# A change to a kernel

A Trainium2 kernel in Tile for eight cores. Each change is traced through the code before it is run; then its result is given, and at the end why.

## The inputs

From the reference program:

~~~python
kernel_name = 'mk_prb_d1_jaxref_r4_f7141c'
~~~

The reference program's inputs, by name, type and shape, before any split over the cores:

~~~text
L0_attn_input_tensor: bfloat16 [8, 512, 256]
L0_attn_ln_gamma: bfloat16 [256]
L0_attn_ln_beta: bfloat16 [256]
L0_attn_W_in: bfloat16 [256, 1160]
L0_attn_b_in: bfloat16 [1160]
L0_attn_A_log: bfloat16 [8]
L0_attn_D_skip: bfloat16 [8]
L0_attn_dt_bias: bfloat16 [8]
L0_attn_W_out: bfloat16 [512, 256]
L0_attn_b_out: bfloat16 [256]
L0_ffn_Wq: bfloat16 [256, 256]
L0_ffn_bq: bfloat16 [256]
L0_ffn_Wk: bfloat16 [256, 256]
L0_ffn_bk: bfloat16 [256]
L0_ffn_Wv: bfloat16 [256, 256]
L0_ffn_bv: bfloat16 [256]
L0_ffn_Wo: bfloat16 [256, 256]
L0_ffn_bo: bfloat16 [256]
L0_ffn_router_w: bfloat16 [256, 1]
L0_ffn_router_b: bfloat16 [1]
L0_ffn_W1: bfloat16 [4, 256, 1024]
L0_ffn_b1: bfloat16 [4, 1024]
L0_ffn_W2: bfloat16 [4, 1024, 256]
L0_ffn_b2: bfloat16 [4, 256]
L0_ffn_ln1_g: bfloat16 [256]
L0_ffn_ln1_b: bfloat16 [256]
L0_ffn_ln2_g: bfloat16 [256]
L0_ffn_ln2_b: bfloat16 [256]
~~~

## The kernel

This version passes the check below. Parts that the changes do not touch are left out, as marked.

~~~python
from concourse import bass, mybir
from concourse.bass import MemoryType
from concourse.libnrt import PhysicalAddress, physical_to_logical_core_id
from concourse.replica_groups import get_dma_mask_from_physical
BF = mybir.dt.bfloat16
F32 = mybir.dt.float32
F16 = mybir.dt.float16
I32 = mybir.dt.int32
ACT = mybir.ActivationFunctionType
OP = mybir.AluOpType
AX = mybir.AxisListType
EPS = 1e-5
def input_shard_spec():
    return {"L0_attn_input_tensor": (("core_a", "core_b", "hbm"), None, None)}
def bc(ap, dim, n):
    s = list(ap.shape)
    return ap.unsqueeze(dim).broadcast_to(s[:dim] + [n] + s[dim:])
def to_rank0(arm):
    rank = arm.logical % 8
    chip = arm.pa.phys - arm.pa.phys % 8
    (dst,) = [c for c in range(chip, chip + 8) if physical_to_logical_core_id(c, arm.node_id_4) == arm.logical - rank]
    pa = PhysicalAddress.from_phys(dst, node_id=arm.node_id_4)
    return rank, pa, (0xFFFF if rank == 0 else get_dma_mask_from_physical(arm.pa.phys, dst))
def kernel(tc, ins, outs):
    nc = tc.nc
    V, S, T, G = nc.vector, nc.scalar, nc.tensor, nc.gpsimd
    A = {k[8:]: v for k, v in ins.items() if k.startswith("L0_attn_")}
    F = {k[7:]: v for k, v in ins.items() if k.startswith("L0_ffn_")}
# ... lines 29 to 32 left out
    with es:
        cst = es.enter_context(tc.tile_pool(name="cst", bufs=1))
        sm = es.enter_context(tc.tile_pool(name="sm", bufs=2))
        hp = es.enter_context(tc.tile_pool(name="hp", bufs=2))
        es_m = contextlib.ExitStack()
        es_a = contextlib.ExitStack()
        pha = es_a.enter_context(tc.tile_pool(name="pha", bufs=1))
        wk = es_a.enter_context(tc.tile_pool(name="wk", bufs=2))
        def ct(shape, dt, name):
            return cst.tile(shape, dt, name=name, tag=name)
        def at(shape, dt, name):
            return pha.tile(shape, dt, name=name, tag=name)
        one_bf = ct([128, 128], BF, "one_bf")
        V.memset(one_bf[:], 1.0)
        ident = ct([128, 128], BF, "ident")
        G.affine_select(out=ident[:], in_=one_bf[:], pattern=[[-1, 128]], compare_op=OP.is_equal, fill=0.0, base=0, channel_multiplier=1)
        x_sb = ct([128, 4, 256], BF, "x_sb")
        def load_w(name, src, eng, kd, n):
            t = (at if name in ("win", "wq", "wkk", "wv", "wout") else ct)([128, kd, n], BF, name)
            eng.dma_start(out=t[:], in_=src.rearrange("(k p) n -> p k n", p=128))
            return t
        vr = ct([16, 128], BF, "vr")
        def row(r, src, n):
            nc.sync.dma_start(out=vr[r:r + n, :], in_=src.rearrange("(r c) -> r c", c=128))
        def bcast(name, src, n):
            t = ct([128, n], BF, name)
            nc.sync.dma_start(out=t[:], in_=bc(src, 0, 128))
            return t
        for tb in range(4):
            (nc.sync if tb % 2 == 0 else nc.scalar).dma_start(out=x_sb[:, tb, :], in_=x_in[0, tb * 128:(tb + 1) * 128, :])
        wq = load_w("wq", F["Wq"][:, :], nc.scalar, 2, 256)
        wkk = load_w("wkk", F["Wk"][:, :], nc.scalar, 2, 256)
        row(0, A["ln_gamma"][:], 2)
        row(2, A["ln_beta"][:], 2)
        row(6, F["bq"][:], 2)
        row(8, F["bk"][:], 2)
        row(10, F["bv"][:], 2)
        win = at([128, 2, 1160], BF, "win")
        nc.sync.dma_start(out=win[:, :, 1024:1160], in_=A["W_in"][:, 1024:1160].rearrange("(k p) n -> p k n", p=128))
        row(4, A["b_in"][1024:1152], 1)
        nc.sync.dma_start(out=vr[5:6, 0:64], in_=A["b_in"][1088:1152].unsqueeze(0))
        nc.sync.dma_start(out=vr[5:6, 64:128], in_=A["b_in"][1024:1088].unsqueeze(0))
        dtb_b = bcast("dtb_b", A["dt_bias"][:], 8)
        binc_b = bcast("binc_b", A["b_in"][1024:1160], 136)
        alog_b = bcast("alog_b", A["A_log"][:], 8)
        vr2 = ct([32, 128], BF, "vr2")
        wv = load_w("wv", F["Wv"][:, :], nc.sync, 2, 256)
        nc.sync.dma_start(out=win[:, :, 512:1024], in_=A["W_in"][:, 512:1024].rearrange("(k p) n -> p k n", p=128))
        dsk_b = bcast("dsk_b", A["D_skip"][:], 8)
        bin_b = bcast("bin_b", A["b_in"][512:1024], 512)
        brow = ct([128, 1024], BF, "brow")
        G.memset(brow[:], 0.0)
        nc.sync.dma_start(out=brow[0:1, 0:512], in_=A["b_in"][0:512].unsqueeze(0))
        nc.sync.dma_start(out=win[:, :, 0:512], in_=A["W_in"][:, 0:512].rearrange("(k p) n -> p k n", p=128))
        wo = load_w("wo", F["Wo"][:, :], nc.sync, 2, 256)
        wout = load_w("wout", A["W_out"][:, :], nc.sync, 4, 256)
        nc.sync.dma_start(out=brow[0:1, 512:768], in_=F["bo"][:].unsqueeze(0))
        nc.sync.dma_start(out=brow[0:1, 768:1024], in_=A["b_out"][:].unsqueeze(0))
        nc.sync.dma_start(out=brow[1:2, 768:1024], in_=F["ln2_b"][:].unsqueeze(0))
        g1_b = bcast("g1_b", F["ln1_g"][:], 256)
        b1l_b = bcast("b1l_b", F["ln1_b"][:], 256)
# ... lines 94 to 102 left out
        for e in range(4):
            nc.sync.dma_start(out=w1[:, e], in_=F["W1"][e].rearrange("(k p) n -> p k n", p=128))
            nc.sync.dma_start(out=w2[:, e], in_=F["W2"][e].rearrange("(k p) n -> p k n", p=128))
        S.preload_act_table_set("natural_log_exp_and_others")
        one_h = ct([128, 128], F16, "one_h")
        G.memset(one_h[:], 1.0)
        ident_h = ct([128, 128], F16, "ident_h")
        G.affine_select(out=ident_h[:], in_=one_h[:], pattern=[[-1, 128]], compare_op=OP.is_equal, fill=0.0, base=0, channel_multiplier=1)
        row0 = ct([128, 128], BF, "row0")
        G.affine_select(out=row0[:], in_=one_bf[:], pattern=[[0, 128]], compare_op=OP.is_ge, fill=0.0, base=0, channel_multiplier=-1)
        row1 = ct([128, 128], BF, "row1")
        G.affine_select(out=row1[:], in_=one_bf[:], pattern=[[0, 128]], compare_op=OP.is_ge, fill=0.0, base=1, channel_multiplier=-1)
        tri_bf = ct([128, 128], BF, "tri_bf")
        G.affine_select(out=tri_bf[:], in_=one_bf[:], pattern=[[1, 128]], compare_op=OP.is_ge, fill=0.0, base=0, channel_multiplier=-1)
        tri_h = ct([128, 128], F16, "tri_h")
        G.affine_select(out=tri_h[:], in_=one_h[:], pattern=[[1, 128]], compare_op=OP.is_ge, fill=0.0, base=0, channel_multiplier=-1)
        u_h = ct([128, 128], F16, "u_h")
        G.affine_select(out=u_h[:], in_=one_h[:], pattern=[[-1, 128]], compare_op=OP.is_gt, fill=0.0, base=0, channel_multiplier=1)
        hm = ct([128, 8], F32, "hm")
        V.memset(hm[:], 1.0)
        G.affine_select(out=hm[:], in_=hm[:], pattern=[[-16, 8]], compare_op=OP.is_ge, fill=0.0, base=0, channel_multiplier=1)
        G.affine_select(out=hm[:], in_=hm[:], pattern=[[16, 8]], compare_op=OP.is_ge, fill=0.0, base=15, channel_multiplier=-1)
        hmx = ct([128, 2], F32, "hmx")
        V.tensor_reduce(out=hmx[:], in_=hm[:].rearrange("p (i j) -> p j i", j=2), axis=AX.X, op=OP.add)
        nhalf = ct([128, 8], F32, "nhalf")
        V.memset(nhalf[:], -0.5)
        def ln_stats(src, name, n):
            st = ct([128, n, 6], F32, name + "st")
            mv = ct([128, n, 2], F32, name + "mv")
            for i in range(n):
                V.bn_stats(out=st[:, i, :], in_=src(i))
            for i in range(n):
                V.bn_aggr(out=mv[:, i, :], in_=st[:, i, :])
            return mv
        psA = es_a.enter_context(tc.tile_pool(name="psA", bufs=3, space=MemoryType.PSUM))
        psS = es_a.enter_context(tc.tile_pool(name="psS", bufs=2, space=MemoryType.PSUM))
        psO = es_a.enter_context(tc.tile_pool(name="psO", bufs=1, space=MemoryType.PSUM))
        def pA(dt=F32, n=512):
            return psA.tile([128, n], dt, name="pA", tag="pA")
        def warm(n):
            wm = pA()
            for i in range(n):
                T.matmul(wm[:, 0:128], lhsT=one_bf[:], rhs=one_bf[:], start=True, stop=True)
        warm(44)
        mv = ln_stats(lambda i: x_sb[:, i, :], "x", 4)
        rs = ct([128, 8], F32, "rs")
        ve = ct([128, 8], F32, "ve")
        V.tensor_scalar(out=ve[:, 0:4], in0=mv[:, :, 1], scalar1=EPS, scalar2=None, op0=OP.add)
        V.scalar_tensor_tensor(out=ve[:, 4:8], in0=ve[:, 0:4], scalar=EPS, in1=mv[:, :, 1], op0=OP.mult, op1=OP.add)
        S.activation(out=ve[:], in_=ve[:], func=ACT.Ln)
        S.activation(out=rs[:], in_=ve[:], func=ACT.Exp, scale=-0.5)
        xn = ct([128, 4, 256], F32, "xn")
        xnb = at([128, 4, 256], BF, "xnb")
        nmb = at([128, 4, 256], BF, "nmb")
        for i in range(4):
            V.tensor_scalar(out=xnb[:, i, :], in0=x_sb[:, i, :], scalar1=mv[:, i, 0:1], scalar2=rs[:, i:i + 1], op0=OP.subtract, op1=OP.mult)
        es_m.enter_context(tc.manual_schedule(engines={mybir.EngineType.PE, mybir.EngineType.Activation}))
        xT = at([128, 2, 512], BF, "xT")
        uT = at([128, 2, 512], BF, "uT")
        for kd in range(2):
            pt = pA(BF, 1024)
            for tb in range(4):
                T.transpose(pt[:, tb * 128:(tb + 1) * 128], xnb[:, tb, kd * 128:(kd + 1) * 128], ident[:])
            if kd == 0:
                S.copy(out=xT[:, kd, :], in_=pt[:, 0:512])
            else:
                V.tensor_copy(out=xT[:, kd, :], in_=pt[:, 0:512])
        vc = ct([128, 16], F32, "vc")
        pt = pA(BF, 1024)
        T.transpose(pt[:, 0:12], vr[0:12, :], ident[0:12, 0:12])
        V.tensor_copy(out=vc[:, 0:12], in_=pt[:, 0:12])
        b1c = ct([128, 32], F32, "b1c")
        def do_b1c():
            pt = pA(BF, 1024)
            T.transpose(pt[:, 0:32], vr2[:], ident[0:32, 0:32])
            V.tensor_copy(out=b1c[:], in_=pt[:, 0:32])
        bq4 = ct([128, 2], F32, "bq4")
        V.tensor_scalar(out=bq4[:], in0=vc[:, 6:8], scalar1=0.25, scalar2=None, op0=OP.mult)
        qT = at([128, 2, 512], BF, "qT")
        kz = at([128, 2, 2, 512], BF, "kz")
        kT = at([128, 2, 512], BF, "kT")
        vaug = at([128, 4, 16, 17], BF, "vaug")
        G.memset(vaug[:, :, :, 16:17], 1.0)
        def proj_fm(w, m):
            p = pA()
            for kd in range(2):
                T.matmul(p[:], lhsT=w[:, kd, m * 128:(m + 1) * 128], rhs=xT[:, kd, :], start=(kd == 0), stop=(kd == 1))
            return p
        def do_q(m):
            p = proj_fm(wq, m)
            S.activation(out=qT[:, m, :], in_=p[:], func=ACT.Identity, bias=bq4[:, m:m + 1], scale=0.25)
        def do_k(m):
            p = proj_fm(wkk, m)
            V.tensor_scalar(out=kT[:, m, :], in0=p[:], scalar1=vc[:, 8 + m:9 + m], scalar2=None, op0=OP.add)
            for j in range(2):
                V.tensor_scalar(out=kz[:, j, m, :], in0=kT[:, m, :], scalar1=hmx[:, j:j + 1], scalar2=None, op0=OP.mult)
        def do_v(kb):
            p = pA()
            for kd in range(2):
                T.matmul(p[:, 0:256], lhsT=xT[:, kd, kb * 128:(kb + 1) * 128], rhs=wv[:, kd, :], start=(kd == 0), stop=(kd == 1))
            src = p[:, 0:256].rearrange("p (h d) -> p h d", d=16)
            if kb % 2 == 0:
                S.copy(out=vaug[:, kb, :, 0:16], in_=src)
            else:
                V.tensor_copy(out=vaug[:, kb, :, 0:16], in_=src)
        for i in range(4):
            V.tensor_scalar(out=nmb[:, i, :], in0=x_sb[:, i, :], scalar1=mv[:, i, 0:1], scalar2=rs[:, 4 + i:5 + i], op0=OP.subtract, op1=OP.mult)
        def do_uT():
            for kd in range(2):
                pt = pA(BF, 1024)
                for tb in range(4):
                    T.transpose(pt[:, tb * 128:(tb + 1) * 128], nmb[:, tb, kd * 128:(kd + 1) * 128], ident[:])
                if kd == 0:
                    V.tensor_scalar(out=uT[:, kd, :], in0=pt[:, 0:512], scalar1=vc[:, kd:kd + 1], scalar2=vc[:, 2 + kd:3 + kd], op0=OP.mult, op1=OP.add)
                else:
                    S.activation(out=uT[:, kd, :], in_=pt[:, 0:512], func=ACT.Identity, scale=vc[:, kd:kd + 1], bias=vc[:, 2 + kd:3 + kd])
        for i in range(4):
            G.tensor_scalar(out=xn[:, i, :], in0=x_sb[:, i, :], scalar1=mv[:, i, 0:1], scalar2=rs[:, i:i + 1], op0=OP.subtract, op1=OP.mult)
        btm = at([128, 4, 128], BF, "btm")
        G.memset(btm[:, :, 64:128], 0.0)
        dtp = ct([128, 4, 8], F32, "dtp")
        dbias = ct([128, 8], F32, "dbias")
        V.tensor_tensor(out=dbias[:], in0=binc_b[:, 128:136], in1=dtb_b[:], op=OP.add)
        dI = at([128, 8, 128], BF, "dI")
        G.tensor_tensor(out=dI[:], in0=bc(ident[:], 1, 8), in1=bc(dsk_b[:], 2, 128), op=OP.mult)
        aneg = ct([128, 8], F32, "aneg")
# ... lines 229 to 234 left out
        dtt = ct([128, 4, 8], F32, "dtt")
        dec = ct([128, 3, 4, 8], F32, "dec")
        def do_dt():
            for tb in range(4):
                p = pA()
                for kd in range(2):
                    T.matmul(p[:, 0:136], lhsT=uT[:, kd, tb * 128:(tb + 1) * 128], rhs=win[:, kd, 1024:1160], start=(kd == 0), stop=(kd == 1))
                V.tensor_tensor(out=dtp[:, tb, :], in0=p[:, 128:136], in1=dbias[:], op=OP.add)
                V.tensor_tensor(out=btm[:, tb, 0:64], in0=p[:, 0:64], in1=binc_b[:, 0:64], op=OP.add)
            V.scalar_tensor_tensor(out=dab[:], in0=dtf, scalar=-1.0, in1=dtf, op0=OP.mult, op1=OP.min)
            S.activation(out=dab[:], in_=dab[:], func=ACT.Exp)
            S.activation(out=dab[:], in_=dab[:], func=ACT.Ln, bias=1.0)
            V.scalar_tensor_tensor(out=dtv[:].rearrange("p a b -> p (a b)"), in0=dtf, scalar=0.0, in1=dab[:], op0=OP.max, op1=OP.add)
            V.tensor_tensor(out=dtt[:], in0=dtv[:], in1=bc(aneg[:], 1, 4), op=OP.mult)
            V.tensor_scalar(out=dta[:], in0=dtt[:], scalar1=-1.0, scalar2=-60000.0, op0=OP.mult, op1=OP.max)
            V.tensor_scalar(out=ldt[:], in0=dtv[:], scalar1=1e-30, scalar2=None, op0=OP.max)
            S.activation(out=lnd[:], in_=ldt[:], func=ACT.Ln)
            S.preload_act_table_set("exp_and_others")
        def do_dec():
            pd = pA()
            dflat = dta[:].rearrange("p a b -> p (a b)")
            T.matmul(pd[:, 0:32], lhsT=tri_h[:], rhs=dflat, start=True, stop=True)
            T.matmul(pd[:, 32:64], lhsT=u_h[:], rhs=dflat, start=True, stop=True)
            T.matmul(pd[:, 64:96], lhsT=one_h[:], rhs=dflat, start=True, stop=True)
            S.activation(out=dec[:].rearrange("p a b c -> p (a b c)"), in_=pd[:, 0:96], func=ACT.Exp)
        attn = ct([128, 4, 256], BF, "attn")
# ... lines 261 to 265 left out
        l1 = ct([128, 4, 2], F32, "l1")
        rs1 = ct([128, 4], F32, "rs1")
        def ln1_t(tb, ps, on_act):
            pt = ps(BF, 1024)
            for kd in range(2):
                T.transpose(pt[:, kd * 128:(kd + 1) * 128], attn[:, tb, kd * 128:(kd + 1) * 128], ident[:])
            for kd in range(2):
                if on_act and kd:
                    S.activation(out=aT[:, kd, tb * 128:(tb + 1) * 128], in_=pt[:, kd * 128:(kd + 1) * 128], func=ACT.Identity, bias=vc[:, 10 + kd:11 + kd])
                else:
                    V.tensor_scalar(out=aT[:, kd, tb * 128:(tb + 1) * 128], in0=pt[:, kd * 128:(kd + 1) * 128], scalar1=vc[:, 10 + kd:11 + kd], scalar2=None, op0=OP.add)
        def ln1_w(tb, ps):
            p = ps()
            T.matmul(p[:, 0:256], lhsT=row0[:], rhs=brow[:, 512:768], start=True, stop=False)
            for kd in range(2):
                T.matmul(p[:, 0:256], lhsT=aT[:, kd, tb * 128:(tb + 1) * 128], rhs=wo[:, kd, :], start=False, stop=(kd == 1))
            V.tensor_tensor(out=x1[:, tb, :], in0=p[:, 0:256], in1=xn[:, tb, :], op=OP.add)
            st = sm.tile([128, 6], F32, name="st", tag="st")
            V.bn_stats(out=st[:], in_=x1[:, tb, :])
            V.bn_aggr(out=l1[:, tb, :], in_=st[:])
        def rstd(dst, mvs, n):
            v2 = sm.tile([128, 4], F32, name="v2", tag="v2")
            V.tensor_scalar(out=v2[:, 0:n], in0=mvs, scalar1=EPS, scalar2=None, op0=OP.add)
            G.tensor_tensor(out=dst, in0=v2[:, 0:n], in1=nhalf[:, 0:n], op=OP.pow)
        def ln1_n(tb, on_act):
            V.scalar_tensor_tensor(out=x1[:, tb, :], in0=x1[:, tb, :], scalar=l1[:, tb, 0:1], in1=g1_b[:], op0=OP.subtract, op1=OP.mult)
            V.scalar_tensor_tensor(out=x1[:, tb, :], in0=x1[:, tb, :], scalar=rs1[:, tb:tb + 1], in1=b1l_b[:], op0=OP.mult, op1=OP.add)
            x1b = sm.tile([128, 256], BF, name="x1b", tag="x1b")
            if on_act:
                S.copy(out=x1b[:], in_=x1[:, tb, :])
            else:
                G.tensor_copy(out=x1b[:], in_=x1[:, tb, :])
            return x1b
        def ln1_x(tb, ps, x1b, on_act):
            pt = ps(BF, 1024)
            for kd in range(2):
                T.transpose(pt[:, kd * 128:(kd + 1) * 128], x1b[:, kd * 128:(kd + 1) * 128], ident[:])
            dst = x1T[:, :, tb * 128:(tb + 1) * 128]
            src = pt[:, 0:256].rearrange("p (k t) -> p k t", k=2)
            if on_act:
                S.copy(out=dst, in_=src)
            else:
                V.tensor_copy(out=dst, in_=src)
            kj = sm.tile([128, 256], F32, name="kj", tag="kj")
            V.scalar_tensor_tensor(out=kj[:], in0=x1[:, tb, :], scalar=1.0, in1=rw_b[:], op0=OP.mult, op1=OP.mult, accum_out=keys[:, tb:tb + 1])
        def router(half):
            hs = slice(half * 2, half * 2 + 2)
            kk = sm.tile([128, 2], F32, name="kk", tag="kk")
            V.tensor_scalar(out=kk[:], in0=keys[:, hs], scalar1=rb_b[:, 0:1], scalar2=None, op0=OP.add)
            ki = sm.tile([128, 2], I32, name="ki", tag="ki")
            kf = sm.tile([128, 2], F32, name="kf", tag="kf")
            gt = sm.tile([128, 2], F32, name="gt", tag="gt")
            V.tensor_copy(out=ki[:], in_=kk[:])
            V.tensor_copy(out=kf[:], in_=ki[:])
            V.tensor_tensor(out=gt[:], in0=kf[:], in1=kk[:], op=OP.is_gt)
            V.tensor_tensor(out=ki[:], in0=kf[:], in1=gt[:], op=OP.subtract)
            V.tensor_scalar(out=ki[:], in0=ki[:], scalar1=3, scalar2=None, op0=OP.bitwise_and)
            V.tensor_copy(out=kf[:], in_=ki[:])
            for e in range(4):
                V.tensor_scalar(out=msk[:, e, hs], in0=kf[:], scalar1=float(e), scalar2=None, op0=OP.is_equal)
        fill = []
        wcb = at([128, 2, 128], BF, "wcb")
        G.tensor_copy(out=wcb[:, :, 0:64], in_=win[:, :, 1088:1152])
        G.tensor_copy(out=wcb[:, :, 64:128], in_=win[:, :, 1024:1088])
        bT = at([128, 512], BF, "bT")
        cT = at([128, 512], BF, "cT")
        G.memset(bT[64:128, :], 0.0)
        def do_bc():
            p = pA()
            for kd in range(2):
                T.matmul(p[:], lhsT=win[:, kd, 1024:1152], rhs=uT[:, kd, :], start=(kd == 0), stop=(kd == 1))
            V.tensor_scalar(out=bT[0:64, :], in0=p[0:64, :], scalar1=vc[0:64, 4:5], scalar2=None, op0=OP.add)
            p = pA()
            for kd in range(2):
                T.matmul(p[:], lhsT=wcb[:, kd, :], rhs=uT[:, kd, :], start=(kd == 0), stop=(kd == 1))
            V.tensor_scalar(out=cT[:], in0=p[:], scalar1=vc[:, 5:6], scalar2=None, op0=OP.add)
        xs = at([128, 4, 512], BF, "xs")
        sz = at([128, 4, 512], BF, "sz")
        dtxe = at([128, 4, 512], BF, "dtxe")
        ded = ct([128, 4, 8], F32, "ded")
        def hv(ap):
            return ap.rearrange("p (h d) -> p h d", d=64)
        def do_xs(tb):
            if tb == 0:
                V.tensor_tensor(out=ded[:], in0=dec[:, 1], in1=dtv[:], op=OP.mult)
            p = pA()
            for kd in range(2):
                T.matmul(p[:], lhsT=uT[:, kd, tb * 128:(tb + 1) * 128], rhs=win[:, kd, 512:1024], start=(kd == 0), stop=(kd == 1))
            V.tensor_tensor(out=xs[:, tb, :], in0=p[:], in1=bin_b[:], op=OP.add)
            G.tensor_tensor(out=hv(dtxe[:, tb, :]), in0=hv(xs[:, tb, :]), in1=bc(ded[:, tb, :], 2, 64), op=OP.mult)
        def do_z(tb):
            p = pA()
            T.matmul(p[:], lhsT=row0[:], rhs=brow[:, 0:512], start=True, stop=False)
            for kd in range(2):
                T.matmul(p[:], lhsT=uT[:, kd, tb * 128:(tb + 1) * 128], rhs=win[:, kd, 0:512], start=False, stop=(kd == 1))
            th = wk.tile([128, 512], BF, name="th", tag="th")
            S.activation(out=th[:], in_=p[:], func=ACT.Tanh, scale=0.5)
            V.scalar_tensor_tensor(out=sz[:, tb, :], in0=th[:], scalar=1.0, in1=p[:], op0=OP.add, op1=OP.mult)
# ... lines 364 to 366 left out
        def do_dr(c):
            drs[c] = wk.tile([128, 8, 128], F16, name="dr", tag="dr")
            G.tensor_tensor(out=drs[c][:], in0=bc(tri_h[:], 1, 8), in1=bc(dta[:, c, :], 2, 128), op=OP.mult)
# ... lines 370 to 372 left out
        ys = {}
        def do_gm(c):
            cs = slice(c * 128, (c + 1) * 128)
            pg = pA()
            T.matmul(pg[:, 0:128], lhsT=bT[:, cs], rhs=cT[:, cs], start=True, stop=True)
            gms[c] = wk.tile([128, 128], BF, name="gm", tag="gm")
            V.tensor_tensor(out=gms[c][:], in0=pg[:, 0:128], in1=tri_bf[:], op=OP.mult)
        def do_L(c, hh):
            if hh == 0:
                Ls[c] = wk.tile([128, 8, 128], BF, name="L", tag="L")
                Ms[c] = wk.tile([128, 8, 128], BF, name="M", tag="M")
            L, M = Ls[c], Ms[c]
            pl = pA()
            T.matmul(pl[:], lhsT=u_h[:], rhs=drs[c][:, hh * 4:hh * 4 + 4, :].rearrange("p a b -> p (a b)"), start=True, stop=False)
            T.matmul(pl[:].rearrange("p (a b) -> p a b", a=4), lhsT=ident_h[:], rhs=bc(lnd[:, c, hh * 4:hh * 4 + 4], 2, 128), start=False, stop=True)
            S.activation(out=L[:, hh * 4:hh * 4 + 4, :].rearrange("p a b -> p (a b)"), in_=pl[:], func=ACT.Exp)
            V.tensor_tensor(out=M[:, hh * 4:hh * 4 + 4, :], in0=L[:, hh * 4:hh * 4 + 4, :], in1=bc(gms[c][:], 1, 4), op=OP.mult)
        yis = {}
        def do_yi(c):
            pi = pA()
            T.matmul(pi[:], lhsT=cT[:, c * 128:(c + 1) * 128], rhs=ss["bf"][:], start=True, stop=True)
            yis[c] = wk.tile([128, 512], BF, name="yi", tag="yi")
            V.tensor_tensor(out=hv(yis[c][:]), in0=hv(pi[:]), in1=bc(dec[:, 0, c, :], 2, 64), op=OP.mult)
        def do_y(c):
            py = pA()
            for h in range(8):
                hs = slice(h * 64, (h + 1) * 64)
                T.matmul(py[:, hs], lhsT=Ms[c][:, h, :], rhs=xs[:, c, hs], start=True, stop=False)
                T.matmul(py[:, hs], lhsT=dI[:, h, :], rhs=xs[:, c, hs], start=False, stop=True)
            y = ys[c] = wk.tile([128, 512], BF, name="y", tag="y")
            if c == 0:
                V.tensor_tensor(out=y[:], in0=py[:], in1=sz[:, c, :], op=OP.mult)
            else:
                V.tensor_tensor(out=y[:], in0=py[:], in1=yis[c][:], op=OP.add)
                V.tensor_tensor(out=y[:], in0=y[:], in1=sz[:, c, :], op=OP.mult)
        def do_yT(c):
            pt = pA(BF, 1024)
            for j in range(4):
                T.transpose(pt[:, j * 128:(j + 1) * 128], ys[c][:, j * 128:(j + 1) * 128], ident[:])
            S.mul(out=yT[:, :, c * 128:(c + 1) * 128], in_=pt[:, 0:512].rearrange("p (j t) -> p j t", j=4), mul=0.5)
        def do_state(c):
            ps = pA()
            T.matmul(ps[:], lhsT=btm[:, c, :], rhs=dtxe[:, c, :], start=True, stop=True)
            nf = wk.tile([128, 512], F32, name="st_f", tag="st_f")
            nb = wk.tile([128, 512], BF, name="st_bf", tag="st_bf")
            if ss["f"] is None:
                V.tensor_copy(out=nf[:], in_=ps[:])
            else:
                tmp = wk.tile([128, 512], F32, name="sttmp", tag="sttmp")
                G.tensor_tensor(out=hv(tmp[:]), in0=hv(ss["f"][:]), in1=bc(dec[:, 2, c, :], 2, 64), op=OP.mult)
                V.tensor_tensor(out=nf[:], in0=tmp[:], in1=ps[:], op=OP.add)
            G.tensor_copy(out=nb[:], in_=nf[:])
            ss["f"], ss["bf"] = nf, nb
        base = ct([128, 4, 256], F32, "base")
        xx = at([128, 4, 256], F32, "xx")
        def do_xx(i):
            G.tensor_tensor(out=xx[:, i, :], in0=x_sb[:, i, :], in1=xn[:, i, :], op=OP.add)
        def do_base(tb):
            p = pA()
            T.matmul(p[:, 0:256], lhsT=row1[:], rhs=brow[:, 768:1024], start=True, stop=False)
            for j in range(4):
                T.matmul(p[:, 0:256], lhsT=yT[:, j, tb * 128:(tb + 1) * 128], rhs=wout[:, j, :], start=False, stop=(j == 3))
            do_xx(tb)
            V.tensor_tensor(out=base[:, tb, :], in0=p[:, 0:256], in1=xx[:, tb, :], op=OP.add)
        o_sb = ct([128, 4, 16], F32, "o_rz")
        ptp = es_a.enter_context(tc.tile_pool(name="ptp", bufs=6))
# ... lines 439 to 441 left out
        bint = ct([1, 1], I32, "bint")
        def check_z(half):
            z = o_sb[:, half * 2:half * 2 + 2, :].rearrange("p a b -> p (a b)")
            V.tensor_reduce(out=lim[:, half, 0:1], in_=z, axis=AX.X, op=OP.max)
            V.tensor_reduce(out=lim[:, half, 1:2], in_=z, axis=AX.X, op=OP.min)
            V.tensor_scalar(out=bad[:, half:half + 1], in0=lim[:, half, 1:2], scalar1=1e-30, scalar2=None, op0=OP.is_lt)
            V.scalar_tensor_tensor(out=badb[:, half:half + 1], in0=lim[:, half, 0:1], scalar=1e20, in1=bad[:, half:half + 1], op0=OP.is_gt, op1=OP.add)
        def flag():
            pz = pA()
            for half in range(2):
                T.matmul(pz[0:1, 0:1], lhsT=one_bf[:, 0:1], rhs=badb[:, half:half + 1], start=(half == 0), stop=(half == 1))
            V.tensor_copy(out=bint[:], in_=pz[0:1, 0:1])
        def do_scores(half, m, j, kp):
            sc = [psS.tile([128, 2, 2, 256], F32, name="sc", tag="sc") for _ in range(2)]
# ... lines 456 to 461 left out
            for a in range(2):
                pt = ptp.tile([128, 2, 2, 256], BF, name="pt", tag="pt")
# ... lines 464 to 467 left out
        def do_pv(half, m, j, pts):
            if j == 0:
                os_[0] = psO.tile([128, 2, 8, 17], F32, name="o", tag="o")
            o = os_[0]
            for i in range(4):
                h8 = 2 * i + j
                for q in range(2):
                    for kb in range(4):
                        T.matmul(o[:, q, h8, :], lhsT=pts[kb // 2][i // 2][:, i % 2, kb % 2, q * 128:(q + 1) * 128], rhs=vaug[:, kb, m * 8 + h8, :], start=(kb == 0), stop=(kb == 3))
            if j == 1:
                qs = slice(half * 2, half * 2 + 2)
                rz = o_sb[:, qs, m * 8:m * 8 + 8]
                V.reciprocal(out=rz, in_=o[:, :, :, 16])
                V.tensor_tensor(out=attn[:, qs, m * 128:(m + 1) * 128].rearrange("p q (h d) -> p q h d", d=16), in0=o[:, :, :, 0:16], in1=bc(rz, 3, 16), op=OP.mult)
                if m == 1:
                    check_z(half)
        def relu(out, p, col, on_act):
            if on_act:
                S.activation(out=out, in_=p, func=ACT.Relu, bias=col)
            else:
                V.tensor_scalar(out=out, in0=p, scalar1=col, scalar2=0.0, op0=OP.add, op1=OP.max)
        def ffn0(e):
            box = {}
            def up(f2, late=False):
                if f2 == 0:
                    box["h"] = hp.tile([128, 8, 256], BF, name="hT", tag="hT")
                hT = box["h"]
                p = pA()
                for i in range(2):
                    f = f2 * 2 + i
                    for kd in range(2):
                        T.matmul(p[:, i * 256:(i + 1) * 256], lhsT=w1[:, e, kd, f * 128:(f + 1) * 128], rhs=x1T[:, kd, 0:256], start=(kd == 0), stop=(kd == 1))
                for i in range(2):
                    f = f2 * 2 + i
                    relu(hT[:, f, :], p[:, i * 256:(i + 1) * 256], b1c[:, e * 8 + f:e * 8 + f + 1], late or f % 3 == 0)
            def down(q):
                hT = box["h"]
                p = pA()
                T.matmul(p[:, 0:256], lhsT=row0[:], rhs=b2r[:, e * 256:(e + 1) * 256], start=True, stop=False)
                for f in range(8):
                    T.matmul(p[:, 0:256], lhsT=hT[:, f, q * 128:(q + 1) * 128], rhs=w2[:, e, f, :], start=False, stop=(f == 7))
                V.scalar_tensor_tensor(out=x1[:, q, :], in0=p[:, 0:256], scalar=msk[:, e, q:q + 1], in1=x1[:, q, :], op0=OP.mult, op1=OP.add)
            return [lambda late=False: up(0, late), lambda late=False: up(1, late), lambda late=False: up(2, late), lambda late=False: up(3, late), lambda: down(0), lambda: down(1)]
        def ln1(half, ps, on_act):
            a = half * 2
            box = []
            return [
                lambda: (ln1_t(a, ps, on_act), ln1_t(a + 1, ps, on_act)),
                lambda: (ln1_w(a, ps), ln1_w(a + 1, ps), rstd(rs1[:, a:a + 2], l1[:, a:a + 2, 1], 2)),
                lambda: box.extend((ln1_n(a, on_act), ln1_n(a + 1, on_act))),
                lambda: (ln1_x(a, ps, box[0], on_act), ln1_x(a + 1, ps, box[1], on_act)),
                lambda: router(half),
            ]
        def pF(dt=F32, n=1024):
            return psS.tile([128, 2 * n if dt == BF else 1024], dt, name="sc", tag="sc")
        def safe_softmax():
            rv = nc.values_load(bint[0:1, 0:1], min_val=0, max_val=256)
            kh = at([128, 1024], BF, "kh")
            pf = at([128, 1024], BF, "pf")
            nm = at([128, 1], F32, "nm")
            rz = at([128, 1], F32, "rz")
            hx = at([128, 8, 256], BF, "hx")
            with tc.If(rv > 0, preferred_fallthrough_block=False):
                with tc.For_i(0, 2, 1) as m:
                    with tc.For_i(0, 8, 1) as h8:
                        hd = h8 + m * 8
                        V.tensor_scalar(out=kh[:, 0:512], in0=kT[:, bass.ds(m, 1), :].rearrange("p a b -> p (a b)"), scalar1=hm[:, bass.ds(h8, 1)], scalar2=None, op0=OP.mult)
                        for qb in range(4):
                            sc = pF()
                            T.matmul(sc[:, 0:512], lhsT=qT[:, bass.ds(m, 1), qb * 128:qb * 128 + 128].rearrange("p a b -> p (a b)"), rhs=kh[:, 0:512], start=True, stop=True)
                            V.tensor_reduce(out=nm[:], in_=sc[:, 0:512], axis=AX.X, op=OP.max, negate=True)
                            S.activation(out=pf[:, 0:512], in_=sc[:, 0:512], func=ACT.Exp, bias=nm[:, 0:1])
                            tp = pF(BF)
                            for kb in range(4):
                                T.transpose(tp[:, kb * 128:(kb + 1) * 128], pf[:, kb * 128:(kb + 1) * 128], ident[:])
                            V.tensor_copy(out=pf[:, 512:1024], in_=tp[:, 0:512])
                            o = pF()
                            for kb in range(4):
                                T.matmul(o[:, 0:17], lhsT=pf[:, 512 + kb * 128:512 + (kb + 1) * 128], rhs=vaug[:, kb, bass.ds(hd, 1), :].rearrange("p a b -> p (a b)"), start=(kb == 0), stop=(kb == 3))
                            V.reciprocal(out=rz[:], in_=o[:, 16:17])
                            V.tensor_scalar(out=attn[:, qb, bass.ds(hd * 16, 16)], in0=o[:, 0:16], scalar1=rz[:, 0:1], scalar2=None, op0=OP.mult)
                for f in ln1(0, pF, False) + ln1(1, pF, False):
                    f()
                with tc.For_i(0, 4, 1) as e:
                    for f in range(8):
                        p = pF()
                        for kd in range(2):
                            T.matmul(p[:, 0:256], lhsT=w1[:, bass.ds(e, 1), kd, f * 128:(f + 1) * 128].rearrange("p a b -> p (a b)"), rhs=x1T[:, kd, 0:256], start=(kd == 0), stop=(kd == 1))
                        V.tensor_scalar(out=hx[:, f, :], in0=p[:, 0:256], scalar1=b1c[:, bass.ds(e * 8 + f, 1)], scalar2=0.0, op0=OP.add, op1=OP.max)
                    for q in range(2):
                        p = pF()
                        T.matmul(p[:, 0:256], lhsT=row0[:], rhs=b2r[:, bass.ds(e * 256, 256)], start=True, stop=False)
                        for f in range(8):
                            T.matmul(p[:, 0:256], lhsT=hx[:, f, q * 128:(q + 1) * 128], rhs=w2[:, bass.ds(e, 1), f, :].rearrange("p a b -> p (a b)"), start=False, stop=(f == 7))
                        V.scalar_tensor_tensor(out=x1[:, q, :], in0=p[:, 0:256], scalar=msk[:, bass.ds(e, 1), q:q + 1].rearrange("p a b -> p (a b)"), in1=x1[:, q, :], op0=OP.mult, op1=OP.add)
        ff = [ffn0(e) for e in range(4)]
        def P(fn, *a):
            return lambda: fn(*a)
        def L2(c):
            return lambda: (do_L(c, 0), do_L(c, 1), do_dr(c + 1) if c < 3 else None)
        def xg(c):
            return lambda: (do_xs(c), do_gm(c))
        la = ln1(0, pA, False)
        plan = [
            [do_dt, P(do_v, 0), P(do_v, 1), P(do_v, 2), P(do_v, 3), P(warm, 4)],
            [do_dec, P(do_dr, 0), do_bc, xg(0), P(do_q, 1), P(do_k, 1)],
            [P(do_z, 0), L2(0), xg(1)],
            [P(do_y, 0), P(do_state, 0), L2(1)],
            [P(do_z, 1), P(do_yT, 0), P(do_yi, 1), xg(2)],
            [P(do_y, 1), P(do_state, 1), L2(2), P(do_base, 0)],
            [P(do_z, 2), P(do_yT, 1), P(do_yi, 2), xg(3)],
            [P(do_y, 2), P(do_state, 2), L2(3), P(do_base, 1)],
            [P(do_z, 3), P(do_yT, 2), P(do_yi, 3), la[0]],
            [la[1], P(do_y, 3), P(do_base, 2), la[2]],
            [P(do_yT, 3), do_b1c, la[3], la[4], ff[0][0], ff[0][1]],
            [P(do_base, 3), ff[0][2], ff[0][3], ff[1][0]],
            [ff[0][4], ff[1][1], ff[1][2], ff[1][3]],
            [ff[0][5], ff[2][0], ff[2][1]],
            [ff[1][4], ff[2][2], ff[2][3]],
            [ff[1][5], ff[3][0], ff[3][1]],
        ]
        warm(8)
        do_q(0)
        do_k(0)
        do_uT()
        warm(10)
        S.activation(out=aneg[:], in_=alog_b[:], func=ACT.Exp)
        steps = [(half, m, j, kp) for half in range(2) for m in range(2) for j in range(2) for kp in range(2)]
        prev = None
        cur = []
        for s, (half, m, j, kp) in enumerate(steps):
            cur.append(do_scores(half, m, j, kp))
            if prev is not None:
                do_pv(*prev)
                prev = None
            if kp == 1:
                prev = (half, m, j, cur)
                cur = []
            for f in plan[s]:
                f()
        do_pv(*prev)
        lb = ln1(1, pA, True)
        def late(f):
            return lambda: f(True)
        for f in [late(ff[3][2]), lb[0], ff[2][4], lb[1], late(ff[3][3]), ff[2][5], lb[2], ff[3][4], flag, lb[3], lb[4], ff[3][5]]:
            f()
        es_m.close()
        safe_softmax()
        es_a.close()
        psW = es.enter_context(tc.tile_pool(name="psW", bufs=3, space=MemoryType.PSUM))
        psB = es.enter_context(tc.tile_pool(name="psB", bufs=4, space=MemoryType.PSUM))
        def pB(dt=F32, n=512):
            return psB.tile([128, n], dt, name="pB", tag="pB")
# ... lines 621 to 623 left out
        def ffn1(tb, e):
            ts = slice(tb * 128, tb * 128 + 128)
            box = []
            def up():
                hT = hp.tile([128, 8, 256], BF, name="hT", tag="hT")
                box.append(hT)
                for f4 in range(2):
                    p = pB()
                    for i in range(4):
                        f = f4 * 4 + i
                        for kd in range(2):
                            T.matmul(p[:, i * 128:(i + 1) * 128], lhsT=w1[:, e, kd, f * 128:(f + 1) * 128], rhs=x1T[:, kd, ts], start=(kd == 0), stop=(kd == 1))
                    for i in range(4):
                        f = f4 * 4 + i
                        relu(hT[:, f, 0:128], p[:, i * 128:(i + 1) * 128], b1c[:, e * 8 + f:e * 8 + f + 1], f % 2 == 0)
            def down():
                hT = box[0]
                p = psW.tile([128, 256], F32, name="pW", tag="pW")
                T.matmul(p[:], lhsT=row0[:], rhs=b2r[:, e * 256:(e + 1) * 256], start=True, stop=False)
                for f in range(8):
                    T.matmul(p[:], lhsT=hT[:, f, 0:128], rhs=w2[:, e, f, :], start=False, stop=(f == 7))
                V.scalar_tensor_tensor(out=x1[:, tb, :], in0=p[:], scalar=msk[:, e, tb:tb + 1], in1=x1[:, tb, :], op0=OP.mult, op1=OP.add)
            return up, down
        every = ct([128, 4, 8, 256], BF, "every")
        cc = es.enter_context(tc.collective(replica_groups=[list(range(8))], shared_outs=[every[:]], sems=4))
        def ln2(tb):
            st = sm.tile([128, 6], F32, name="st", tag="st")
            V.bn_stats(out=st[:], in_=x1[:, tb, :])
            V.bn_aggr(out=l2[:, tb, :], in_=st[:])
            rstd(rs2[:, tb:tb + 1], l2[:, tb, 1:2], 1)
            V.scalar_tensor_tensor(out=x1[:, tb, :], in0=x1[:, tb, :], scalar=l2[:, tb, 0:1], in1=g2_b[:], op0=OP.subtract, op1=OP.mult)
            V.scalar_tensor_tensor(out=mine[:, tb, :], in0=x1[:, tb, :], scalar=rs2[:, tb:tb + 1], in1=base[:, tb, :], op0=OP.mult, op1=OP.add)
            for arm in tc.SwitchCoreId([mybir.EngineType.Pool]):
                rank, pa, mask = to_rank0(arm)
                cc.remote_dma(every[:, tb, rank, :], mine[:, tb, :], remote_sem=cc.sems[tb], pid=pa.pnc, routing_id=pa.rid, dma_engine_mask=mask)
            with tc.If(pid == 0):
                cc.wait_inc(cc.sems[tb], 96, acquire=[every[:, tb]])
                nc.sync.dma_start(out=outs[0][:, tb * 128:(tb + 1) * 128, :].rearrange("r p d -> p r d"), in_=every[:, tb])
        units = [(tb, *ffn1(tb, e)) for tb in (2, 3) for e in range(4)]
        units[0][1]()
        for n, (tb, up, down) in enumerate(units):
            if n + 1 < len(units):
# ... lines 666 to 674 left out
~~~

## The check

Each version is built for the chip and then run in the instruction-level simulator with its race detector on. The run must end, and the outputs must be finite and agree with the reference within bounds. A version can fail by a data race, a semaphore race, a deadlock, NaN or inf, wrong values, a read of memory that it has not written, or a refusal by the build. The simulator fills memory that was never written with NaN and refuses most reads of bytes that still belong to an earlier tile. Tile gives a tile its slot at its first write; tiles of one tag take their slots in the order in which the code first writes them, while other ready work may be reordered; a deadlock over slots is found when the kernel is built.

## Change 1, to the kernel above

~~~diff
--- before.py
+++ after.py
@@ -46,6 +46,14 @@
         V.memset(one_bf[:], 1.0)
         ident = ct([128, 128], BF, "ident")
         G.affine_select(out=ident[:], in_=one_bf[:], pattern=[[-1, 128]], compare_op=OP.is_equal, fill=0.0, base=0, channel_multiplier=1)
+        hm = ct([128, 8], F32, "hm")
+        V.memset(hm[:], 1.0)
+        G.affine_select(out=hm[:], in_=hm[:], pattern=[[-16, 8]], compare_op=OP.is_ge, fill=0.0, base=0, channel_multiplier=1)
+        G.affine_select(out=hm[:], in_=hm[:], pattern=[[16, 8]], compare_op=OP.is_ge, fill=0.0, base=15, channel_multiplier=-1)
+        hmx = ct([128, 2], F32, "hmx")
+        V.tensor_reduce(out=hmx[:], in_=hm[:].rearrange("p (i j) -> p j i", j=2), axis=AX.X, op=OP.add)
+        nhalf = ct([128, 8], F32, "nhalf")
+        V.memset(nhalf[:], -0.5)
         x_sb = ct([128, 4, 256], BF, "x_sb")
         def load_w(name, src, eng, kd, n):
             t = (at if name in ("win", "wq", "wkk", "wv", "wout") else ct)([128, kd, n], BF, name)
@@ -67,11 +75,11 @@
         row(6, F["bq"][:], 2)
         row(8, F["bk"][:], 2)
         row(10, F["bv"][:], 2)
-        win = at([128, 2, 1160], BF, "win")
-        nc.sync.dma_start(out=win[:, :, 1024:1160], in_=A["W_in"][:, 1024:1160].rearrange("(k p) n -> p k n", p=128))
         row(4, A["b_in"][1024:1152], 1)
         nc.sync.dma_start(out=vr[5:6, 0:64], in_=A["b_in"][1088:1152].unsqueeze(0))
         nc.sync.dma_start(out=vr[5:6, 64:128], in_=A["b_in"][1024:1088].unsqueeze(0))
+        win = at([128, 2, 1160], BF, "win")
+        nc.sync.dma_start(out=win[:, :, 1024:1160], in_=A["W_in"][:, 1024:1160].rearrange("(k p) n -> p k n", p=128))
         dtb_b = bcast("dtb_b", A["dt_bias"][:], 8)
         binc_b = bcast("binc_b", A["b_in"][1024:1160], 136)
         alog_b = bcast("alog_b", A["A_log"][:], 8)
@@ -118,14 +126,6 @@
         G.affine_select(out=tri_h[:], in_=one_h[:], pattern=[[1, 128]], compare_op=OP.is_ge, fill=0.0, base=0, channel_multiplier=-1)
         u_h = ct([128, 128], F16, "u_h")
         G.affine_select(out=u_h[:], in_=one_h[:], pattern=[[-1, 128]], compare_op=OP.is_gt, fill=0.0, base=0, channel_multiplier=1)
-        hm = ct([128, 8], F32, "hm")
-        V.memset(hm[:], 1.0)
-        G.affine_select(out=hm[:], in_=hm[:], pattern=[[-16, 8]], compare_op=OP.is_ge, fill=0.0, base=0, channel_multiplier=1)
-        G.affine_select(out=hm[:], in_=hm[:], pattern=[[16, 8]], compare_op=OP.is_ge, fill=0.0, base=15, channel_multiplier=-1)
-        hmx = ct([128, 2], F32, "hmx")
-        V.tensor_reduce(out=hmx[:], in_=hm[:].rearrange("p (i j) -> p j i", j=2), axis=AX.X, op=OP.add)
-        nhalf = ct([128, 8], F32, "nhalf")
-        V.memset(nhalf[:], -0.5)
         def ln_stats(src, name, n):
             st = ct([128, n, 6], F32, name + "st")
             mv = ct([128, n, 2], F32, name + "mv")
@@ -156,7 +156,11 @@
         nmb = at([128, 4, 256], BF, "nmb")
         for i in range(4):
             V.tensor_scalar(out=xnb[:, i, :], in0=x_sb[:, i, :], scalar1=mv[:, i, 0:1], scalar2=rs[:, i:i + 1], op0=OP.subtract, op1=OP.mult)
-        es_m.enter_context(tc.manual_schedule(engines={mybir.EngineType.PE, mybir.EngineType.Activation}))
+        man = {mybir.EngineType.PE, mybir.EngineType.Activation}
+        es_m.enter_context(tc.manual_schedule(engines=man | {mybir.EngineType.DVE}))
+        def do_nmb(i):
+            V.tensor_scalar(out=nmb[:, i, :], in0=x_sb[:, i, :], scalar1=mv[:, i, 0:1], scalar2=rs[:, 4 + i:5 + i], op0=OP.subtract, op1=OP.mult)
+        do_nmb(0)
         xT = at([128, 2, 512], BF, "xT")
         uT = at([128, 2, 512], BF, "uT")
         for kd in range(2):
@@ -167,6 +171,8 @@
                 S.copy(out=xT[:, kd, :], in_=pt[:, 0:512])
             else:
                 V.tensor_copy(out=xT[:, kd, :], in_=pt[:, 0:512])
+        for i in range(1, 4):
+            do_nmb(i)
         vc = ct([128, 16], F32, "vc")
         pt = pA(BF, 1024)
         T.transpose(pt[:, 0:12], vr[0:12, :], ident[0:12, 0:12])
@@ -180,7 +186,9 @@
         V.tensor_scalar(out=bq4[:], in0=vc[:, 6:8], scalar1=0.25, scalar2=None, op0=OP.mult)
         qT = at([128, 2, 512], BF, "qT")
         kz = at([128, 2, 2, 512], BF, "kz")
-        kT = at([128, 2, 512], BF, "kT")
+        bkm = ct([128, 2, 2], F32, "bkm")
+        for j in range(2):
+            V.tensor_scalar(out=bkm[:, j, :], in0=vc[:, 8:10], scalar1=hmx[:, j:j + 1], scalar2=None, op0=OP.mult)
         vaug = at([128, 4, 16, 17], BF, "vaug")
         G.memset(vaug[:, :, :, 16:17], 1.0)
         def proj_fm(w, m):
@@ -193,9 +201,8 @@
             S.activation(out=qT[:, m, :], in_=p[:], func=ACT.Identity, bias=bq4[:, m:m + 1], scale=0.25)
         def do_k(m):
             p = proj_fm(wkk, m)
-            V.tensor_scalar(out=kT[:, m, :], in0=p[:], scalar1=vc[:, 8 + m:9 + m], scalar2=None, op0=OP.add)
             for j in range(2):
-                V.tensor_scalar(out=kz[:, j, m, :], in0=kT[:, m, :], scalar1=hmx[:, j:j + 1], scalar2=None, op0=OP.mult)
+                V.tensor_scalar(out=kz[:, j, m, :], in0=p[:], scalar1=hmx[:, j:j + 1], scalar2=bkm[:, j, m:m + 1], op0=OP.mult, op1=OP.add)
         def do_v(kb):
             p = pA()
             for kd in range(2):
@@ -205,8 +212,6 @@
                 S.copy(out=vaug[:, kb, :, 0:16], in_=src)
             else:
                 V.tensor_copy(out=vaug[:, kb, :, 0:16], in_=src)
-        for i in range(4):
-            V.tensor_scalar(out=nmb[:, i, :], in0=x_sb[:, i, :], scalar1=mv[:, i, 0:1], scalar2=rs[:, 4 + i:5 + i], op0=OP.subtract, op1=OP.mult)
         def do_uT():
             for kd in range(2):
                 pt = pA(BF, 1024)
@@ -222,7 +227,6 @@
         G.memset(btm[:, :, 64:128], 0.0)
         dtp = ct([128, 4, 8], F32, "dtp")
         dbias = ct([128, 8], F32, "dbias")
-        V.tensor_tensor(out=dbias[:], in0=binc_b[:, 128:136], in1=dtb_b[:], op=OP.add)
         dI = at([128, 8, 128], BF, "dI")
         G.tensor_tensor(out=dI[:], in0=bc(ident[:], 1, 8), in1=bc(dsk_b[:], 2, 128), op=OP.mult)
         aneg = ct([128, 8], F32, "aneg")
@@ -235,6 +239,7 @@
         dtt = ct([128, 4, 8], F32, "dtt")
         dec = ct([128, 3, 4, 8], F32, "dec")
         def do_dt():
+            V.tensor_tensor(out=dbias[:], in0=binc_b[:, 128:136], in1=dtb_b[:], op=OP.add)
             for tb in range(4):
                 p = pA()
                 for kd in range(2):
@@ -244,6 +249,7 @@
             V.scalar_tensor_tensor(out=dab[:], in0=dtf, scalar=-1.0, in1=dtf, op0=OP.mult, op1=OP.min)
             S.activation(out=dab[:], in_=dab[:], func=ACT.Exp)
             S.activation(out=dab[:], in_=dab[:], func=ACT.Ln, bias=1.0)
+        def do_dt2():
             V.scalar_tensor_tensor(out=dtv[:].rearrange("p a b -> p (a b)"), in0=dtf, scalar=0.0, in1=dab[:], op0=OP.max, op1=OP.add)
             V.tensor_tensor(out=dtt[:], in0=dtv[:], in1=bc(aneg[:], 1, 4), op=OP.mult)
             V.tensor_scalar(out=dta[:], in0=dtt[:], scalar1=-1.0, scalar2=-60000.0, op0=OP.mult, op1=OP.max)
@@ -479,7 +485,7 @@
                 rz = o_sb[:, qs, m * 8:m * 8 + 8]
                 V.reciprocal(out=rz, in_=o[:, :, :, 16])
                 V.tensor_tensor(out=attn[:, qs, m * 128:(m + 1) * 128].rearrange("p q (h d) -> p q h d", d=16), in0=o[:, :, :, 0:16], in1=bc(rz, 3, 16), op=OP.mult)
-                if m == 1:
+                if m == 1 and half == 0:
                     check_z(half)
         def relu(out, p, col, on_act):
             if on_act:
@@ -508,16 +514,17 @@
                     T.matmul(p[:, 0:256], lhsT=hT[:, f, q * 128:(q + 1) * 128], rhs=w2[:, e, f, :], start=False, stop=(f == 7))
                 V.scalar_tensor_tensor(out=x1[:, q, :], in0=p[:, 0:256], scalar=msk[:, e, q:q + 1], in1=x1[:, q, :], op0=OP.mult, op1=OP.add)
             return [lambda late=False: up(0, late), lambda late=False: up(1, late), lambda late=False: up(2, late), lambda late=False: up(3, late), lambda: down(0), lambda: down(1)]
-        def ln1(half, ps, on_act):
-            a = half * 2
+        def ln1_blk(tb, ps, on_act):
             box = []
             return [
-                lambda: (ln1_t(a, ps, on_act), ln1_t(a + 1, ps, on_act)),
-                lambda: (ln1_w(a, ps), ln1_w(a + 1, ps), rstd(rs1[:, a:a + 2], l1[:, a:a + 2, 1], 2)),
-                lambda: box.extend((ln1_n(a, on_act), ln1_n(a + 1, on_act))),
-                lambda: (ln1_x(a, ps, box[0], on_act), ln1_x(a + 1, ps, box[1], on_act)),
-                lambda: router(half),
+                lambda: ln1_t(tb, ps, on_act),
+                lambda: (ln1_w(tb, ps), rstd(rs1[:, tb:tb + 1], l1[:, tb:tb + 1, 1], 1)),
+                lambda: box.append(ln1_n(tb, on_act)),
+                lambda: ln1_x(tb, ps, box[0], on_act),
             ]
+        def ln1(half, ps, on_act):
+            blk = [ln1_blk(half * 2 + q, ps, on_act) for q in range(2)]
+            return [lambda i=i: (blk[0][i](), blk[1][i]()) for i in range(4)] + [lambda: router(half)]
         def pF(dt=F32, n=1024):
             return psS.tile([128, 2 * n if dt == BF else 1024], dt, name="sc", tag="sc")
         def safe_softmax():
@@ -531,7 +538,8 @@
                 with tc.For_i(0, 2, 1) as m:
                     with tc.For_i(0, 8, 1) as h8:
                         hd = h8 + m * 8
-                        V.tensor_scalar(out=kh[:, 0:512], in0=kT[:, bass.ds(m, 1), :].rearrange("p a b -> p (a b)"), scalar1=hm[:, bass.ds(h8, 1)], scalar2=None, op0=OP.mult)
+                        V.tensor_tensor(out=kh[:, 512:1024], in0=kz[:, 0, bass.ds(m, 1), :].rearrange("p a b -> p (a b)"), in1=kz[:, 1, bass.ds(m, 1), :].rearrange("p a b -> p (a b)"), op=OP.add)
+                        V.tensor_scalar(out=kh[:, 0:512], in0=kh[:, 512:1024], scalar1=hm[:, bass.ds(h8, 1)], scalar2=None, op0=OP.mult)
                         for qb in range(4):
                             sc = pF()
                             T.matmul(sc[:, 0:512], lhsT=qT[:, bass.ds(m, 1), qb * 128:qb * 128 + 128].rearrange("p a b -> p (a b)"), rhs=kh[:, 0:512], start=True, stop=True)
@@ -569,20 +577,20 @@
             return lambda: (do_xs(c), do_gm(c))
         la = ln1(0, pA, False)
         plan = [
-            [do_dt, P(do_v, 0), P(do_v, 1), P(do_v, 2), P(do_v, 3), P(warm, 4)],
-            [do_dec, P(do_dr, 0), do_bc, xg(0), P(do_q, 1), P(do_k, 1)],
-            [P(do_z, 0), L2(0), xg(1)],
-            [P(do_y, 0), P(do_state, 0), L2(1)],
-            [P(do_z, 1), P(do_yT, 0), P(do_yi, 1), xg(2)],
-            [P(do_y, 1), P(do_state, 1), L2(2), P(do_base, 0)],
-            [P(do_z, 2), P(do_yT, 1), P(do_yi, 2), xg(3)],
-            [P(do_y, 2), P(do_state, 2), L2(3), P(do_base, 1)],
-            [P(do_z, 3), P(do_yT, 2), P(do_yi, 3), la[0]],
-            [la[1], P(do_y, 3), P(do_base, 2), la[2]],
-            [P(do_yT, 3), do_b1c, la[3], la[4], ff[0][0], ff[0][1]],
-            [P(do_base, 3), ff[0][2], ff[0][3], ff[1][0]],
-            [ff[0][4], ff[1][1], ff[1][2], ff[1][3]],
-            [ff[0][5], ff[2][0], ff[2][1]],
+            [do_dt],
+            [do_dt2, do_dec, P(do_dr, 0), P(do_v, 0), P(do_v, 1), P(do_v, 2), P(do_v, 3), do_bc, xg(0), P(warm, 4)],
+            [P(do_q, 1), P(do_k, 1), L2(0), P(do_z, 0)],
+            [P(do_y, 0), P(do_state, 0), xg(1), L2(1)],
+            [P(do_yi, 1), P(do_y, 1), P(do_state, 1), P(do_yT, 0), P(do_z, 1)],
+            [xg(2), P(do_base, 0), L2(2)],
+            [P(do_yi, 2), P(do_y, 2), P(do_state, 2), P(do_yT, 1), P(do_z, 2)],
+            [xg(3), P(do_base, 1), L2(3)],
+            [P(do_yi, 3), la[0], P(do_yT, 2), P(warm, 6)],
+            [la[1], P(do_y, 3), P(do_base, 2), P(do_z, 3)],
+            [la[2], do_b1c, P(warm, 12), la[3], la[4], ff[0][0]],
+            [ff[0][1], P(do_yT, 3), ff[0][2], ff[0][3], ff[1][0]],
+            [ff[0][4], P(do_base, 3), ff[1][1], ff[1][2]],
+            [ff[0][5], ff[1][3], ff[2][0], ff[2][1]],
             [ff[1][4], ff[2][2], ff[2][3]],
             [ff[1][5], ff[3][0], ff[3][1]],
         ]
@@ -592,6 +600,8 @@
         do_uT()
         warm(10)
         S.activation(out=aneg[:], in_=alog_b[:], func=ACT.Exp)
+        es_m.close()
+        es_m.enter_context(tc.manual_schedule(engines=man))
         steps = [(half, m, j, kp) for half in range(2) for m in range(2) for j in range(2) for kp in range(2)]
         prev = None
         cur = []
@@ -606,10 +616,10 @@
             for f in plan[s]:
                 f()
         do_pv(*prev)
-        lb = ln1(1, pA, True)
+        b2, b3 = ln1_blk(2, pA, True), ln1_blk(3, pA, True)
         def late(f):
             return lambda: f(True)
-        for f in [late(ff[3][2]), lb[0], ff[2][4], lb[1], late(ff[3][3]), ff[2][5], lb[2], ff[3][4], flag, lb[3], lb[4], ff[3][5]]:
+        for f in [late(ff[3][2]), b2[0], b3[0], late(ff[3][3]), b2[1], b3[1], P(check_z, 1), ff[2][4], b2[2], b3[2], flag, ff[2][5], b2[3], ff[3][4], b3[3], ff[3][5], P(warm, 8)]:
             f()
         es_m.close()
         safe_softmax()
@@ -659,6 +669,7 @@
             with tc.If(pid == 0):
                 cc.wait_inc(cc.sems[tb], 96, acquire=[every[:, tb]])
                 nc.sync.dma_start(out=outs[0][:, tb * 128:(tb + 1) * 128, :].rearrange("r p d -> p r d"), in_=every[:, tb])
+        router(1)
         units = [(tb, *ffn1(tb, e)) for tb in (2, 3) for e in range(4)]
         units[0][1]()
         for n, (tb, up, down) in enumerate(units):
~~~

### Trace

1. The diff, in order.
 - `hm`, `hmx` and `nhalf` move up, unchanged (`cst`, one tag each).
 - The `win` tile and its 1024:1160 load move below three `vr` loads.
 - The manual schedule gains DVE for the first section; `do_nmb(0)` precedes the `xT` copies and 1..3 follow; the old nmb loop goes.
 - `kT` is removed; `bkm` [128,2,2] F32 is added; `do_k` writes `kz` straight from PSUM.
 - The `dbias` add moves into `do_dt`; the tail of `do_dt` becomes `do_dt2`.
 - `check_z(1)` leaves `do_pv` and is placed in the tail list.
 - `ln1` is split into `ln1_blk` per block.
 - The fallback rebuilds K in `kh[:, 512:1024]`.
 - `plan` is rewritten.
 - The schedule context is closed and re-entered with `man`.
 - The tail list is reordered, with `b2`/`b3` blocks and a `warm(8)`.
 - `router(1)` moves to just before `units`.

2. Moved constants. `hm` is written by `V.memset(hm[:], 1.0)` and two `G.affine_select` before `V.tensor_reduce` reads it. They need nothing that the earlier position lacks. The moved `win` DMA writes columns 1024:1160, and the later DMAs write 512:1024 and 0:512, so all 1160 columns are still loaded. Closed.

3. DVE in program order: can it wait on something behind it? The printed DVE order is nmb 0, the `xT` kd=1 copy, nmb 1..3, `vc`, `bq4`, `bkm`, then `kz` in `do_k(0)` and `uT` kd=0. nmb needs `x_sb`, `mv` and `rs`, all issued earlier. `xT` needs four PE transposes of `xnb`, which DVE wrote before the section. `do_k(0)` needs the matmuls over `xT`, whose kd=0 half ACT copies earlier in its own order. No printed line waits on a later one. Lines 229 to 234 lie inside the section and are left out. `do_uT` reads all four `nmb` blocks after they are traced. The second `es_m.enter_context(...)` follows a `close()`, which empties an ExitStack and leaves it usable.

4. Is the new K arithmetic right? The old value is (p + bk[m]) * hmx[j]. The new one is `p * hmx[:, j] + bkm[:, j, m]`, with `bkm[:, j, :] = vc[:, 8:10] * hmx[:, j]`. For j=0, m=1 the bias is vc[:, 9]*hmx[:, 0], as before. Both pointer scalars are F32, so they share a dtype. `in0` is the only tensor input from PSUM, which VectorE can read. In the fallback, the parity masks sum to 1 on each partition, so kz[0]+kz[1] restores K; `kh` has 1024 columns, so 512:1024 fits. `kT` has no other printed reader. `do_scores` is partly left out, so its operands are not visible.

5. `dbias` is written at the head of `do_dt`, before the four adds into `dtp`. In `do_dt2`, `dab` comes from `do_dt` in step 0, and `do_dt2` opens plan[1] ahead of `do_dec`, which reads `dta`. Closed by that order.

6. Attention order. `do_v(0..3)` run in plan[1]; the first `do_pv` is at s=2, before plan[2] runs. `do_q(1)` and `do_k(1)` run in plan[2]; the first m=1 scores are at s=4. Both are in time.

7. The plan's SSM chain, walked by hand for each index.
 - c=0: xg(0) in plan[1] writes `xs[:, 0]`, `dtxe[:, 0]` and `gms[0]`; `do_dr(0)` precedes it. plan[2] runs L2(0), then `do_z(0)`, which writes `sz[:, 0, :]`. plan[3] runs `do_y(0)`, which reads `Ms[0]`, `xs[:, 0]` and `sz[:, 0, :]`. All are written.
 - c=1: plan[3] ends with state(0), xg(1) and L2(1). plan[4] is `[P(do_yi, 1), P(do_y, 1), P(do_state, 1), P(do_yT, 0), P(do_z, 1)]`. `do_yi(1)` reads `ss["bf"]` from state 0, which is present.
 - `do_y(1)` takes the else branch: `V.tensor_tensor(out=y[:], in0=y[:], in1=sz[:, c, :], op=OP.mult)`. Who has written `sz[:, 1, :]` by then?

8. The only printed writer of `sz` is `V.scalar_tensor_tensor(out=sz[:, tb, :], in0=th[:], ...)` in `do_z(tb)`. `do_z(1)` is the last entry of plan[4], three calls after `do_y(1)`. Before the change, `do_z(1)` opened plan[4] and `do_y(1)` opened plan[5], so the order is reversed.
 Could dependency tracking restore it? It works from the order in which instructions are traced: the read comes first and the write later, so the later write is ordered after the read, the wrong way round. Could the gate have moved into `do_yT`? The printed `do_yT` only transposes `ys[c]` and multiplies by 0.5, and no hunk touches `do_y` or `do_yT`. The suspicion holds.

9. The same for the other indices. c=2: plan[6] has `do_y(2)` third from the start's `do_yi(2)` group and `do_z(2)` last, so `sz[:, 2]` is read unwritten. Correction in wording: `do_y(2)` is the second entry of plan[6] and `do_z(2)` the fifth. c=3: plan[9] has `do_y(3)` second and `do_z(3)` fourth. Three of the four blocks are affected.

10. What do the bytes hold? `sz` is `at([128, 4, 512], BF, "sz")`, with its own tag in `pha`, bufs=1. The pool is opened once near the start, no printed pool is closed before it, and `es_a` closes only after `safe_softmax()`. Only block 0 of `sz` has been written by then, through `do_z(0)`. No earlier tile owned these bytes as far as the printed lines show, so blocks 1 to 3 have never been written and hold the simulator's NaN fill. The product puts NaN in every element of `y` for c=1. `do_yT(1)` carries it into `yT`, and `do_base(1)` into `base` and on into `mine`.

11. Remaining places. The `y` tag has two slots: y(2) takes the slot of y(0), whose last reader `do_yT(0)` stands earlier, in plan[4]. `x1b` has two slots, and b2[2] and b3[2] are followed by their readers b2[3] and b3[3]. `flag` follows `check_z(1)` in the tail list, so both columns of `badb` are written. PSUM for the phase is 3 banks of `pA`, two `sc` tiles of 4096 bytes (4 banks) and one `o` of 1088 bytes (1 bank): 8, unchanged. `router(1)` precedes `units`, which read `msk[:, e, 2:4]`; the `keys` columns 2 and 3 come from b2[3] and b3[3].

12. Weighing. Steps 2 to 6 and 11 show no fault in the printed lines. Steps 7 to 10 show one that every schedule meets: `do_y(1)` multiplies by `sz[:, 1, :]` before `do_z(1)` writes it, and blocks 2 and 3 follow. The root is a read of never-written SBUF (G by cause). Those bytes are NaN-filled rather than owned by an earlier tile, so the forecast is that it shows itself as NaN, first in `y` of block 1.

Verdict before the run: it produces NaN or inf (chance of passing: 3 in 100).

### Result

The version read memory that it had not written, or went out of bounds.

~~~text
concourse.bass_interp.WorkerFailure: Worker process crashed during simulation: 1 (exit code 1), 2 (exit code 1), 3 (exit code 1), 4 (exit code 1), 5 (exit code 1), 6 (exit code 1), 7 (exit code 1), 8 (exit code 1)
Worker 1 raised RuntimeError: Attempt to read data for sbuf tensor sz_353 (id: 81) accessed memory that's uninitialized
(The other workers' errors are in this exception's `raised`, and on stderr.)
~~~

## Trying a fix

Step 8 found this fault: the message's `sz_353` is the `sz` tile, whose block 1 `do_y(1)` reads before `do_z(1)` writes it. Step 9 gives the same slip for blocks 2 and 3, so all three rows of `plan` need mending.

~~~diff
--- before.py
+++ after.py
@@ -582,10 +582,10 @@
             [P(do_q, 1), P(do_k, 1), L2(0), P(do_z, 0)],
             [P(do_y, 0), P(do_state, 0), xg(1), L2(1)],
-            [P(do_yi, 1), P(do_y, 1), P(do_state, 1), P(do_yT, 0), P(do_z, 1)],
+            [P(do_yi, 1), P(do_z, 1), P(do_y, 1), P(do_state, 1), P(do_yT, 0)],
             [xg(2), P(do_base, 0), L2(2)],
-            [P(do_yi, 2), P(do_y, 2), P(do_state, 2), P(do_yT, 1), P(do_z, 2)],
+            [P(do_yi, 2), P(do_z, 2), P(do_y, 2), P(do_state, 2), P(do_yT, 1)],
             [xg(3), P(do_base, 1), L2(3)],
             [P(do_yi, 3), la[0], P(do_yT, 2), P(warm, 6)],
-            [la[1], P(do_y, 3), P(do_base, 2), P(do_z, 3)],
+            [la[1], P(do_z, 3), P(do_y, 3), P(do_base, 2)],
             [la[2], do_b1c, P(warm, 12), la[3], la[4], ff[0][0]],
             [ff[0][1], P(do_yT, 3), ff[0][2], ff[0][3], ff[1][0]],
~~~

Each `do_z(c)` now stands before `do_y(c)`, so every block of `sz` is written before it is read. No tile is added, and the PSUM tiles are taken in an order whose inputs all come from earlier calls. Recounting the other chains of `plan` shows no second unwritten read or slot cycle. The left-out lines, such as the score reads of `kz`, keep a hidden second fault possible. Chance of passing: 88 in 100.

The patched version passed the check.

The run confirms that with `do_z(c)` ahead of `do_y(c)` in the three rows the version passes; it tested the three changed rows together, so none is proven alone, and the patched version was not run on a chip. The patch cures the fault. It gives up the change's placing of these `do_z` calls behind `do_y`. Moving `do_y(c)` behind `do_z(c)`, still ahead of `do_yT(c)`, should also do, though that was not run.

## Why change 1 failed

The deciding rule is that a value must be written before it is read. It comes from code order and the message: Tile orders accesses as traced, so it keeps a read traced first ahead of the write. Before the change the plan protected the same multiply: `do_z(1)`, `do_z(2)` and `do_z(3)` opened plan[4], [6] and [8], ahead of `do_y` in plan[5], [7] and [9].

On a chip (not run) `y` would be multiplied by leftover bytes instead of the gate, so it would be harmed.

The trace in hindsight. The cause was forecast correctly, but the way it appears was not. Steps 7 and 8 decided it.

Step 12 is false in "it shows itself as NaN, first in `y` of block 1": the run stopped with a RuntimeError at the read, "uninitialized". The verdict line, "it produces NaN or inf", is wrong for the same reason. Step 10's account of NaN carried into `yT`, `base` and `mine` was therefore not reached.

The result settles step 10's doubt about the bytes: they are unwritten. Step 9 corrected its own position for `do_y(2)`. Steps 3 and 4 rest partly on left-out lines (229 to 234, and `do_scores`). The failing run does not settle them, but the patched version keeps them unchanged and passed, so the check finds no fault there. No second fault was named, and none showed.

To carry over. When a plan of traced calls is reordered, look up for each moved call the operands it reads and check that each block's writer stands earlier for every index, since Tile keeps a read traced before its write in that order. A read of never-written bytes may be refused at the read itself, before any NaN travels on.
